# A change to a kernel

A Trainium2 kernel in Tile. Each change is traced through the code before it is run; then its result is given, and at the end why.

## The inputs

The reference program's inputs, by name, type and shape:

~~~text
x: float32 [64, 32, 256]
ctx_1024: float32 [64, 257, 256]
L0_xattn_Wq: float32 [256, 256]
L0_xattn_bq: float32 [256]
L0_xattn_Wk: float32 [256, 256]
L0_xattn_bk: float32 [256]
L0_xattn_Wv: float32 [256, 256]
L0_xattn_bv: float32 [256]
L0_xattn_Wo: float32 [256, 256]
L0_xattn_bo: float32 [256]
L0_attn_Wqkv: float32 [256, 768]
L0_attn_bqkv: float32 [768]
L0_attn_Wout: float32 [256, 256]
L0_attn_bout: float32 [256]
L0_attn_Wgate: float32 [256, 256]
L0_attn_bgate: float32 [256]
L0_attn_pos_bias: float32 [40, 16]
L0_ffn_w_gate: float32 [768, 256]
L0_ffn_w_up: float32 [768, 256]
L0_ffn_w_down: float32 [256, 768]
L1_xattn_Wq: float32 [256, 256]
L1_xattn_bq: float32 [256]
L1_xattn_Wk: float32 [256, 256]
L1_xattn_bk: float32 [256]
L1_xattn_Wv: float32 [256, 256]
L1_xattn_bv: float32 [256]
L1_xattn_Wo: float32 [256, 256]
L1_xattn_bo: float32 [256]
L1_attn_Wqkv: float32 [256, 768]
L1_attn_bqkv: float32 [768]
L1_attn_W1p: float32 [256, 64]
L1_attn_W2p: float32 [256, 64]
L1_attn_plucker_scale: float32 [16]
L1_attn_Wout: float32 [256, 256]
L1_attn_bout: float32 [256]
L1_ffn_w1_w: float32 [1024, 256]
L1_ffn_w1_s: float32 [1024]
L1_ffn_w2_w: float32 [1024, 256]
L1_ffn_w2_s: float32 [1024]
L1_ffn_h1_w: float32 [1024, 1024]
L1_ffn_h1_s: float32 [1024]
L1_ffn_h2_w: float32 [1024, 1024]
L1_ffn_h2_s: float32 [1024]
L1_ffn_w3_w: float32 [256, 1024]
L1_ffn_w3_s: float32 [256]
~~~

## The kernel

This version passes the check below. Parts that the changes do not touch are left out, as marked.

~~~python
from contextlib import ExitStack
import numpy as np
import concourse.bass as bass
import concourse.tile as tile
from concourse import bass_isa, mybir
from concourse._compat import with_exitstack
from concourse.masks import make_identity
F32 = mybir.dt.float32
AF = mybir.ActivationFunctionType
ALU = mybir.AluOpType
AX = mybir.AxisListType
PSUM = bass.MemoryType.PSUM
B, L, D, S = 64, 32, 256, 257
H, HD = 16, 16
NT = B * L
P = 128
NTILE = NT // P
NST = NTILE // 4
ST = 4 * P
CH = 86
F0 = 768
F1 = 1024
# ... lines 23 to 26 left out
_COLS = {}
_n = 0
for _name, _w in (
    ("x0_bq", 2), ("x0_bk", 2), ("a0_bq", 2), ("a0_bk", 2), ("a0_bg", 2),
    ("x1_bq", 2), ("x1_bk", 2), ("a1_bq", 2), ("a1_bk", 2), ("plk", 1),
    ("w1_s", 8), ("w2_s", 8), ("h1_s", 8), ("h2_s", 8),
):
    _COLS[_name] = (_n, _n + _w)
    _n += _w
NCOL = _n
_ROWS = {n: i for i, n in enumerate(
    ("x0_bv", "x0_bo", "a0_bv", "a0_bo", "x1_bv", "x1_bo", "a1_bv", "a1_bo", "w3_s"))}
NROW = len(_ROWS)
M_H8, M_H16, M_CAUSAL, M_BATCH, M_J = 0, 8, 24, 56, 60
NMASK = M_J + 96
def bc(ap, axis, n):
    a = ap.unsqueeze(axis)
    shape = list(a.shape)
    shape[axis] = n
    return a.to_broadcast(shape)
@with_exitstack
def tile_perceiver(ctx: ExitStack, tc: tile.TileContext, d: dict, out: bass.AP):
# ... lines 49 to 62 stand in the diff
        nc.sync.dma_start(x[:, 4 * st : 4 * st + 4, :], x_view[:, 4 * st : 4 * st + 4, :])
    cols = const.tile([P, NCOL], F32, tag="cols", name="cols")
    nc.scalar.dma_start(cols, d["cols"])
    masks = const.tile([P, NMASK], F32, tag="masks", name="masks")
    nc.scalar.dma_start(masks, d["masks"])
    rows = const.tile([P, NROW, D], F32, tag="rows", name="rows")
    nc.scalar.dma_start(
        rows.rearrange("p r e -> p (r e)"), d["rows"].partition_broadcast(P)
    )
    posb = const.tile([P, H, L], F32, tag="posb", name="posb")
    nc.scalar.dma_start(posb.rearrange("p h s -> p (h s)"), d["posb"])
    ident = const.tile([P, P], F32, tag="ident", name="ident")
    make_identity(nc, ident)
    eps = const.tile([P, 1], F32, tag="eps", name="eps")
    nc.gpsimd.memset(eps, EPS)
    def col(name, i=0):
        a = _COLS[name][0] + i
        return cols[:, a : a + 1]
    def row(name):
        return rows[:, _ROWS[name], :]
    h8 = masks[:, M_H8 : M_H8 + 8]
    h16 = masks[:96, M_H16 : M_H16 + 16]
# ... lines 85 to 92 stand in the diff
    def load_w(pool, name, n, kt=2):
        w = pool.tile([P, kt, n], F32, tag=name, name=name)
        nc.sync.dma_start(w, d[name].rearrange("(k p) n -> p k n", p=P))
        return w
    def ln_stats(t0, n, tag):
        st6 = small.tile([P, n, 6], F32, tag=f"st6{tag}", name="st6", bufs=1)
        mv = small.tile([P, n, 2], F32, tag=f"mv{tag}", name="mv", bufs=2)
        for i in range(n):
            nc.vector.bn_stats(st6[:, i, :], x[:, t0 + i, :])
            nc.vector.bn_aggr(mv[:, i, :], st6[:, i, :])
        std = small.tile([P, n], F32, tag=f"std{tag}", name="std", bufs=1)
        nc.scalar.activation(std, mv[:, :, 1], AF.Sqrt, bias=eps)
        rstd = small.tile([P, n], F32, tag=f"rstd{tag}", name="rstd", bufs=2)
        nc.vector.reciprocal(rstd, std)
        return mv, rstd
    def ln_transposed(pool, t0, stats, i0, dst):
        mv, rstd = stats
        xns = []
        for i in range(4):
            xn = pool.tile([P, D], F32, tag="xn", name="xn", bufs=4)
            nc.vector.tensor_scalar(
                xn, x[:, t0 + i, :], mv[:, i0 + i, 0:1], rstd[:, i0 + i : i0 + i + 1],
                ALU.subtract, ALU.mult,
# ... lines 116 to 122 stand in the diff
                )
            nc.scalar.copy(dst[:, k, :], pt)
    def proj_T(w, c0, src, i):
        pm = mm_bank(i)
        for k in range(2):
            nc.tensor.matmul(
                pm, lhsT=w[:, k, c0 : c0 + P], rhs=src[:, k, :], start=(k == 0), stop=(k == 1)
            )
        return pm
    def proj_qk(pool, w, c0, src, bias, tag):
        o = pool.tile([P, 2, ST], F32, tag=tag, name=tag, bufs=2)
        for m in range(2):
# ... lines 135 to 152 stand in the diff
        qb = pool.tile([P, 2, 4, 8, L], F32, tag=tag, name=tag, bufs=2)
        for m in range(2):
            nc.vector.tensor_tensor(
                qb[:, m],
                bc(aT[:, m, i * P : (i + 1) * P].rearrange("p (b l) -> p b l", b=4), 2, 8),
                bc(bc(h8, 1, 4), 3, L),
# ... lines 159 to 193 stand in the diff
        on = pool.tile([P, H, HD], F32, tag="on", name="on", bufs=2)
# ... lines 195 to 201 stand in the diff
                on.rearrange("p h e -> p (h e)")[:, k * P : (k + 1) * P],
                ident,
            )
        oT = pool.tile([P, 2, P], F32, tag="oT", name="oT", bufs=2)
        pt2 = pt[:, : 2 * P].rearrange("p (k n) -> p k n", k=2)
        if gate is None:
            nc.scalar.copy(oT, pt2)
# ... lines 209 to 243 stand in the diff
                if next(gen, going) is going:
# ... lines 245 to 256 stand in the diff
    def add_row(st, name):
# ... lines 258 to 271 stand in the diff
        nc.sync.dma_start(cT[:, :, :ST], c_view[:, :, :ST])
        x0_wq = load_w(wp, "x0_wq", D)
        x0_wv = load_w(wp, "x0_wv", D)
        x0_wo = load_w(wp, "x0_wo", D)
        for st in range(1, NST):
            nc.sync.dma_start(cT[:, :, st * ST : (st + 1) * ST], c_view[:, :, st * ST : (st + 1) * ST])
# ... lines 278 to 329 stand in the diff
        wdnT = wp.tile([P, NF, D], F32, tag="wdnT", name="wdnT")
        def round_(t):
            nc.vector.tensor_scalar(t, t, MAGIC, MAGIC, ALU.add, ALU.subtract)
        with tc.tile_pool(name="deq", bufs=1) as pool:
            for name, dst, no, ni in (
                ("f0_up", wupT, F0, D), ("f0_gt", wgtT, F0, D), ("f0_dn", wdnT, D, F0),
            ):
                a = no // P
                w = pool.tile([P, a, ni], F32, tag="w", name="w", bufs=2)
                nc.sync.dma_start(w, d[name].rearrange("(a p) i -> p a i", p=P))
                nb = a * ni // 32
                wb = w.rearrange("p a (n e) -> p (a n) e", e=32)
                s = pool.tile([P, nb], F32, tag="s", name="s", bufs=2)
                nc.vector.tensor_reduce(s, wb, AX.X, ALU.max, apply_absolute_value=True)
                nc.vector.tensor_scalar(s, s, 1.0 / 7.0, 1e-12, ALU.mult, ALU.max)
                rs = pool.tile([P, nb], F32, tag="rs", name="rs", bufs=2)
                nc.vector.reciprocal(rs, s)
                nc.vector.tensor_tensor(wb, wb, bc(rs, 2, 32), ALU.mult)
                round_(wb)
# ... lines 349 to 355 stand in the diff
                            pt[:, n * P : (n + 1) * P], w[:, j, k * P : (k + 1) * P], ident
                        )
                    nc.scalar.copy(dst[:, k, j0 * P : (j0 + 2) * P], pt[:, : 2 * P])
        with tc.tile_pool(name="f0", bufs=1) as pool:
            def scale_of(mx, tag):
                m1 = small.tile([P, 1], F32, tag="m1", name="m1")
                nc.vector.tensor_reduce(m1, mx, AX.X, ALU.max)
                m2 = small.tile([P, 1], F32, tag="m2", name="m2")
                nc.gpsimd.partition_all_reduce(m2, m1, P, bass_isa.ReduceOp.max)
                s = small.tile([P, 1], F32, tag=f"s{tag}", name="s", bufs=1)
                nc.vector.tensor_scalar(s, m2, 1.0 / QMAX, 1e-12, ALU.mult, ALU.max)
                r = small.tile([P, 1], F32, tag=f"r{tag}", name="r", bufs=1)
                nc.vector.reciprocal(r, s)
                return s, r
            def qdq(t, sr, eng):
                s, r = sr
                eng.tensor_scalar(t, t, r, MAGIC, ALU.mult, ALU.add)
                eng.tensor_scalar(t, t, MAGIC, s, ALU.subtract, ALU.mult)
            xT = pool.tile([P, 2, NST, ST], F32, tag="xT", name="xT")
            mx = small.tile([P, 2 * NST], F32, tag="mx_x", name="mx_x", bufs=1)
            stats = ln_stats(0, NTILE, "all")
            for st in range(NST):
                ln_transposed(pool, 4 * st, stats, 4 * st, xT[:, :, st, :])
                for k in range(2):
                    nc.vector.tensor_reduce(
                        mx[:, 2 * st + k : 2 * st + k + 1], xT[:, k, st, :], AX.X, ALU.max,
                        apply_absolute_value=True,
                    )
            sr = scale_of(mx, "x")
            for st in range(NST):
                qdq(xT[:, :, st, :], sr, nc.vector)
# ... lines 387 to 389 left out
            for w, t, tag in ((wgtT, g, "g"), (wupT, u, "u")):
                mx = small.tile([P, NF], F32, tag=f"mx_{tag}", name="mx", bufs=1)
                for m in range(NF):
                    for n in range(NST):
                        pm = mm_bank(n)
                        for k in range(2):
                            nc.tensor.matmul(
                                pm, lhsT=w[:, k, m * P : (m + 1) * P], rhs=xT[:, k, n, :],
                                start=(k == 0), stop=(k == 1),
                            )
                        nc.scalar.copy(t[:, m, n * ST : (n + 1) * ST], pm)
                    nc.vector.tensor_reduce(
                        mx[:, m : m + 1], t[:, m, :], AX.X, ALU.max, apply_absolute_value=True
                    )
                srs.append(scale_of(mx, tag))
            mx = small.tile([P, NF, 2], F32, tag="mx_h", name="mx_h", bufs=1)
            HT = NT // 2
            for m in range(NF):
                for n in range(2):
# ... lines 409 to 412 left out
                    nc.vector.tensor_scalar(sg, sg, 65536.0, 65535.0, ALU.mult, ALU.min)
                    round_(sg)
                    nc.vector.scalar_tensor_tensor(
                        gm, sg, 1.0 / 65536.0, gm, ALU.mult, ALU.mult
                    )
                    nc.vector.tensor_reduce(
                        mx[:, m, n : n + 1], gm, AX.X, ALU.max, apply_absolute_value=True
                    )
                qdq(u[:, m, :], srs[1], nc.gpsimd)
            sr = scale_of(mx.rearrange("p m n -> p (m n)"), "h")
            mx = small.tile([P, NF], F32, tag="mx_o", name="mx_o", bufs=1)
            for m in range(NF):
                qdq(g[:, m, :], sr, nc.vector)
                nc.vector.tensor_tensor(u[:, m, :], g[:, m, :], u[:, m, :], ALU.mult)
                nc.vector.tensor_reduce(
                    mx[:, m : m + 1], u[:, m, :], AX.X, ALU.max, apply_absolute_value=True
                )
            sr = scale_of(mx, "o")
# ... lines 431 to 437 stand in the diff
                            start=(m == 0), stop=(m == NF - 1),
                        )
                    nc.vector.tensor_tensor(x[:, t, :], po[:, :D], x[:, t, :], ALU.add)
    w_f1a = ctx.enter_context(tc.tile_pool(name="w_f1a", bufs=1))
    ctx_v = d["ctxT"].rearrange("(k p) b s -> p k b s", p=P)
    with tc.tile_pool(name="x1", bufs=1) as pool:
        vbs = []
        for n in range(3):
            vb = pool.tile([CH, 3, H, 17], F32, tag=f"vb{n}", name=f"vb{n}")
            nc.gpsimd.memset(vb[:, :, :, HD : HD + 1], 1.0)
            vbs.append(vb)
        cts = {}
        def load_ctx(b2):
            if b2 < B // 2:
                cts[b2] = pool.tile([P, 2, 2, S], F32, tag="ct", name="ct", bufs=4)
                for k in range(2):
                    nc.sync.dma_start(cts[b2][:, k], ctx_v[:, k, 2 * b2 : 2 * b2 + 2, :])
        for b2 in range(3):
# ... lines 456 to 469 stand in the diff
                        start=(k == 0), stop=(k == 1),
                    )
                nc.scalar.activation(kb[:, m, :], pm[:, :S], AF.Identity, bias=col("x1_bk", m))
# ... lines 473 to 479 stand in the diff
                        start=(k == 0), stop=(k == 1),
                    )
                nc.vector.tensor_tensor(
                    vb[:r, c, :, 0:HD],
                    pm[:r, :D].rearrange("p (h e) -> p h e", h=H),
                    row("x1_bv")[:r].rearrange("p (h e) -> p h e", h=H),
                    ALU.add,
# ... lines 487 to 493 stand in the diff
                    lhsT=qb[:, gr // 2, j, hs : hs + 4, :].rearrange("p h l -> p (h l)"),
                    rhs=kb[:, gr // 2, :],
                    start=True, stop=True,
                )
                nm = small.tile([P, 1], F32, tag="nm", name="nm", bufs=4)
                nc.vector.tensor_reduce(nm, ps[:, :S], AX.X, ALU.max, negate=True)
                nc.scalar.activation(pe[:, gr, :], ps[:, :S], AF.Exp, bias=nm)
            return pe, vb
        def weigh(b, pe, vb, ot):
            j = b % 4
# ... lines 504 to 510 stand in the diff
                    )
                dst = pT[:r, c].rearrange("p g n -> p (g n)")
                if c == 1:
# ... lines 514 to 520 stand in the diff
                    nc.tensor.matmul(
                        po[:, gr * 68 : (gr + 1) * 68],
                        lhsT=pT[:r, c, gr, :],
                        rhs=vb[:r, c, 4 * gr : 4 * gr + 4, :].rearrange("p h e -> p (h e)"),
                        start=(c == 0), stop=(c == 2),
                    )
            pv = po[:, : 4 * 68].rearrange("p (g h e) -> p g h e", g=4, h=4)
            for hh in range(4):
                nc.vector.tensor_copy(
                    ot[j * L : (j + 1) * L, :, hh, :], pv[hh * L : (hh + 1) * L, :, hh, :]
                )
        def close(t, ot):
            on = normalize(pool, ot.rearrange("p g h e -> p (g h) e"))
            yield
            yield from out_proj(pool, t, on, x1_wo)
        stats = ln_stats(0, NTILE, "all")
        def queries(st):
            xT = pool.tile([P, 2, ST], F32, tag="xT", name="xT", bufs=2)
            ln_transposed(pool, 4 * st, stats, 4 * st, xT)
            add_row(st, "x1_bo")
            return proj_qk(pool, x1_wq, 0, xT, "x1_bq", "qT")
        pending, closing = None, iter(())
        qT = queries(0)
        for t in range(NTILE):
            qb = spread(pool, qT, t % 4, "qb")
            ot = pool.tile([P, 4, 4, 17], F32, tag="ot", name="ot", bufs=2)
            for j in range(4):
                b = 4 * t + j
                if b % 2 == 0:
                    load_ctx(b // 2 + 3)
                pe, vb = attend(b, qb)
                next(closing, None)
                if pending is not None:
                    weigh(*pending)
                    if j == 0:
                        closing = close(t - 1, pending[3])
                pending = (b, pe, vb, ot)
            if t % 4 == 3 and t + 1 < NTILE:
                qT = queries(t // 4 + 1)
# ... lines 560 to 572 stand in the diff
                        pm[:, i * P : (i + 1) * P], lhsT=xT[:, k, i * P : (i + 1) * P],
                        rhs=a1_wp[:, k, :], start=(k == 0), stop=(k == 1),
                    )
            pm4 = pm.rearrange("p (i c) -> p i c", i=4)
            nc.scalar.copy(p1, pm4[:, :, 0:64])
            nc.scalar.copy(p2, pm4[:, :, 64:128])
            a = p1.rearrange("p i (h c) -> p (i h) c", c=4)
            b = p2.rearrange("p i (h c) -> p (i h) c", c=4)
            ln = pool.tile([P, NP, 6], F32, tag="ln", name="ln")
            tmp = pool.tile([P, NP, 6], F32, tag="lt", name="lt")
            c0 = 0
            for f in range(3):
                n = 3 - f
                fa = a[:, :, f : f + 1].to_broadcast([P, NP, n])
                fb = b[:, :, f : f + 1].to_broadcast([P, NP, n])
                sl = slice(c0, c0 + n)
                nc.vector.tensor_tensor(ln[:, :, sl], b[:, :, f + 1 : 4], fa, ALU.mult)
                nc.vector.tensor_tensor(tmp[:, :, sl], a[:, :, f + 1 : 4], fb, ALU.mult)
                c0 += n
            nc.vector.tensor_tensor(ln, ln, tmp, ALU.subtract)
            nc.vector.tensor_tensor(tmp, ln, ln, ALU.mult)
            ss = pool.tile([P, NP], F32, tag="ss", name="ss", bufs=2)
            nc.vector.tensor_reduce(ss, tmp, AX.X, ALU.add)
            nc.vector.tensor_scalar(ss, ss, 1e-24, None, ALU.max)
            nc.scalar.activation(ss, ss, AF.Sqrt)
            rn = pool.tile([P, NP], F32, tag="rn", name="rn", bufs=2)
# ... lines 599 to 637 stand in the diff
        out_v = out.rearrange("(t p) e -> p t e", p=P)
        for st in range(NST):
            xT = pool.tile([P, 2, ST], F32, tag="xT", name="xT", bufs=2)
            ln_transposed(pool, 4 * st, stats, 4 * st, xT)
            h = pool.tile([P, MF, ST], F32, tag="h", name="h")
            for m in range(MF):
                pa = proj_T(f1_w1, m * P, xT, 0)
                sl = pool.tile([P, ST], F32, tag="sl", name="sl", bufs=2)
                nc.scalar.activation(sl, pa, AF.Silu, scale=col("w1_s", m))
                pb = proj_T(f1_w2, m * P, xT, 1)
                nc.vector.scalar_tensor_tensor(
                    h[:, m, :], pb, col("w2_s", m), sl, ALU.mult, ALU.mult
                )
            for w, s, tag in ((f1_h1, "h1_s", "h1"), (f1_h2, "h2_s", "h2")):
                hn = pool.tile([P, MF, ST], F32, tag=tag, name=tag)
                for m in range(MF):
                    pm = mm_bank(m)
                    for k in range(MF):
                        nc.tensor.matmul(
                            pm, lhsT=w[:, k, m * P : (m + 1) * P], rhs=h[:, k, :],
                            start=(k == 0), stop=(k == MF - 1),
                        )
                    nc.scalar.activation(hn[:, m, :], pm, AF.Gelu, scale=col(s, m))
# ... lines 661 to 667 stand in the diff
                        start=(k == 0), stop=(k == MF - 1),
                    )
                y = pool.tile([P, D], F32, tag="y", name="y", bufs=3)
                nc.vector.tensor_tensor(y, po[:, :D], row("w3_s"), ALU.mult)
                nc.vector.tensor_tensor(y, y, x[:, t, :], ALU.add)
                nc.sync.dma_start(out_v[:, t, :], y)
def _masks():
    m = np.zeros((P, NMASK), np.float32)
    p = np.arange(P)
    m[p, M_H8 + p // HD] = 0.25
    m[p[:96], M_H16 + p[:96] // 6] = 1.0
    m[:, M_CAUSAL : M_CAUSAL + L] = np.where(np.arange(L)[None] <= (p % L)[:, None], 0.0, NEG)
    m[p, M_BATCH + p // L] = 1.0
    for c, sign in enumerate((1.0, -1.0, 1.0, 1.0, -1.0, 1.0)):
        for h in range(H):
            m[6 * h + c, M_J + 6 * h + 5 - c] = sign
    return m
def _layout(a):
    T = np.ascontiguousarray
    x0, a0, f0 = (lambda n: a["L0_xattn_" + n]), (lambda n: a["L0_attn_" + n]), (lambda n: a["L0_ffn_" + n])
    x1, a1, f1 = (lambda n: a["L1_xattn_" + n]), (lambda n: a["L1_attn_" + n]), (lambda n: a["L1_ffn_" + n])
    ctx = a["ctx_1024"]
    plk = np.zeros((P, 1), np.float32)
    plk[:96, 0] = np.repeat(a1("plucker_scale"), 6)
    parts = {
        "x0_bq": x0("bq"), "x0_bk": x0("bk"),
        "a0_bq": a0("bqkv")[:D], "a0_bk": a0("bqkv")[D : 2 * D], "a0_bg": a0("bgate"),
        "x1_bq": x1("bq"), "x1_bk": x1("bk"),
        "a1_bq": a1("bqkv")[:D], "a1_bk": a1("bqkv")[D : 2 * D],
        "w1_s": f1("w1_s"), "w2_s": f1("w2_s"), "h1_s": f1("h1_s"), "h2_s": f1("h2_s"),
    }
    cols = [plk if n == "plk" else parts[n].reshape(-1, P).T for n in _COLS]
    rows = {
        "x0_bv": x0("bv"), "x0_bo": x0("bo"), "a0_bv": a0("bqkv")[2 * D :], "a0_bo": a0("bout"),
        "x1_bv": x1("bv"), "x1_bo": x1("bo"), "a1_bv": a1("bqkv")[2 * D :], "a1_bo": a1("bout"),
        "w3_s": f1("w3_s"),
    }
    off = np.maximum(np.arange(P)[:, None] % L - np.arange(L)[None], 0)
    posb = a0("pos_bias")[off].transpose(0, 2, 1).reshape(P, H * L)
    return {
        "x": a["x"].reshape(NT, D),
        "ctxT": T(ctx.transpose(2, 0, 1)),
        "ctx32T": T(ctx[:, :L].transpose(2, 0, 1)).reshape(D, NT),
        "cols": T(np.concatenate(cols, axis=1)),
        "rows": T(np.concatenate([rows[n] for n in _ROWS])),
        "masks": _masks(),
        "posb": T(posb),
        "x0_wq": T(x0("Wq").T), "x0_wk": T(x0("Wk").T), "x0_wv": T(x0("Wv").T), "x0_wo": T(x0("Wo").T),
        "a0_wqkv": a0("Wqkv"), "a0_wg": a0("Wgate"), "a0_wo": a0("Wout"),
        "f0_up": f0("w_up"), "f0_gt": f0("w_gate"), "f0_dn": f0("w_down"),
        "x1_wq": T(x1("Wq").T), "x1_wk": T(x1("Wk").T), "x1_wv": T(x1("Wv").T), "x1_wo": T(x1("Wo").T),
        "a1_wqkv": a1("Wqkv"), "a1_wp": T(np.concatenate([a1("W1p"), a1("W2p")], axis=1)),
        "a1_wo": a1("Wout"),
        "f1_w1": T(f1("w1_w").T), "f1_w2": T(f1("w2_w").T), "f1_h1": T(f1("h1_w").T),
        "f1_h2": T(f1("h2_w").T), "f1_w3": T(f1("w3_w").T),
    }
def kernel(**inputs):
    import concourse.bacc as _bacc
    from concourse.bass_utils import run_bass_kernel_spmd as _run
    nc = _bacc.Bacc("TRN2", target_bir_lowering=False, num_devices=1)
    arrays, aps = {}, {}
    for name, a in _layout({k: np.asarray(v) for k, v in inputs.items()}).items():
# ... lines 730 to 738 left out
    return np.asarray(r.results[0]["out_0_dram"]).reshape(B, L, D)
~~~

## The check

Each version is built for the chip and then run in the instruction-level simulator with its race detector on. The run must end, and the outputs must be finite and agree with the reference within bounds. A version can fail by a data race, a semaphore race, a deadlock, NaN or inf, wrong values, a read of memory that it has not written, or a refusal by the build. The simulator fills memory that was never written with NaN and refuses most reads of bytes that still belong to an earlier tile. Tile gives a tile its slot at its first write; tiles of one tag take their slots in the order in which the code first writes them, while other ready work may be reordered; a deadlock over slots is found when the kernel is built. The race detector takes semaphore waits and drains, with what follows from them, as order. Queue order serves between TensorE's matmuls and transposes, except in the row-tile case below; on another engine it does not order a compute instruction's write after an earlier compute instruction's read, whatever the distance. It also counts as data races, when nothing orders them, two engines on one PSUM bank and 32-partition quadrant, reads included; two matmuls from different row tiles of one tiling mode into one bank and quadrant; and two Pool instructions in which different Q7 cores both read or both write the same 16 partitions, the cores being counted from each operand's start partition. A wait on an engine's compute instruction covers its earlier compute instructions. Most reads of SBUF or PSUM bytes last written under another tensor's name are refused, padding included.

## Change 1, to the kernel above

~~~diff
--- before.py
+++ after.py
@@ -49,14 +49,15 @@
     nc = tc.nc
     const = ctx.enter_context(tc.tile_pool(name="const", bufs=1))
     small = ctx.enter_context(tc.tile_pool(name="small", bufs=3))
-    psT = ctx.enter_context(tc.tile_pool(name="psT", bufs=2, space=PSUM))
-    psP = ctx.enter_context(tc.tile_pool(name="psP", bufs=2, space=PSUM))
-    psS = ctx.enter_context(tc.tile_pool(name="psS", bufs=2, space=PSUM))
-    psO = ctx.enter_context(tc.tile_pool(name="psO", bufs=2, space=PSUM))
-    def bank(pool, tag):
-        return pool.tile([P, 512], F32, tag=tag, name=tag)
+    ps = {}
+    def psum_plan(stack, **bufs):
+        ps.clear()
+        for tag, n in bufs.items():
+            ps[tag] = stack.enter_context(tc.tile_pool(name=f"ps_{tag}", bufs=n, space=PSUM))
+    def bank(tag):
+        return ps[tag].tile([P, 512], F32, tag=tag, name=tag)
     def mm_bank(i):
-        return bank(psP, "mm") if i % 2 == 0 else bank(psS, "sc")
+        return bank("mm") if i % 2 == 0 or "sc" not in ps else bank("sc")
     x = const.tile([P, NTILE, D], F32, tag="x", name="x")
     x_view = d["x"].rearrange("(t p) e -> p t e", p=P)
     for st in range(NST):
@@ -85,8 +86,22 @@
     causal = masks[:, M_CAUSAL : M_CAUSAL + L]
     bmask = masks[:, M_BATCH : M_BATCH + 4]
     jmat = masks[:96, M_J : M_J + 96]
-    nc.vector.tensor_tensor(posb, posb, bc(causal, 1, H), ALU.add)
-    mask0 = bc(causal, 1, H)
+    posb2 = const.tile([P, 2, 2, 2, 4, L], F32, tag="posb2", name="posb2")
+    posr = posb.rearrange("p (m r h) s -> p m r h s", m=2, r=2)
+    for i2 in range(2):
+        for m in range(2):
+            for r in range(2):
+                nc.vector.tensor_tensor(posb2[:, r, i2, m], posr[:, m, r], bc(causal, 1, 4), ALU.add)
+    posb2 = posb2.rearrange("p r i m h s -> p (r i m h) s")
+    mask0 = bc(causal, 1, 32)
+    h4 = const.tile([P, 4], F32, tag="h4", name="h4")
+    nc.vector.tensor_tensor(h4, h8[:, 0:4], h8[:, 4:8], ALU.add)
+    bias_of_head = {}
+    for _b in ("x0_bk", "a0_bk", "a1_bk"):
+        bh = const.tile([P, 2, 4], F32, tag=f"bh_{_b}", name=f"bh_{_b}")
+        c0 = _COLS[_b][0]
+        nc.vector.tensor_tensor(bh, bc(cols[:, c0 : c0 + 2], 2, 4), bc(h4, 1, 2), ALU.mult)
+        bias_of_head[_b] = bh
     half_bg = const.tile([P, 2], F32, tag="half_bg", name="half_bg")
     a = _COLS["a0_bg"][0]
     nc.vector.tensor_scalar(half_bg, cols[:, a : a + 2], 0.5, None, ALU.mult)
@@ -116,7 +131,7 @@
             )
             xns.append(xn)
         for k in range(2):
-            pt = bank(psT, "tr")
+            pt = bank("tr" if "tr" in ps else "mm")
             for i in range(4):
                 nc.tensor.transpose(
                     pt[:, i * P : (i + 1) * P], xns[i][:, k * P : (k + 1) * P], ident
@@ -135,18 +150,40 @@
             pm = proj_T(w, c0 + m * P, src, m)
             nc.scalar.activation(o[:, m, :], pm, AF.Identity, bias=col(bias, m))
         return o
-    def proj_v(w, c0, src, bias, va):
-        for i in range(4):
-            pm = mm_bank(i)
-            for k in range(2):
-                nc.tensor.matmul(
-                    pm[:, :D], lhsT=src[:, k, i * P : (i + 1) * P], rhs=w[:, k, c0 : c0 + D],
-                    start=(k == 0), stop=(k == 1),
-                )
+    def proj_k_spread(pool, w, c0, src, bias):
+        kb = pool.tile([P, 2, 16, 4, L], F32, tag="kb", name="kb", bufs=2)
+        bh = bias_of_head[bias]
+        for m in range(2):
+            pm = proj_T(w, c0 + m * P, src, 0)
+            for h in range(4):
+                nc.scalar.activation(
+                    kb[:, m, :, h, :],
+                    pm.rearrange("p (b l) -> p b l", l=L),
+                    AF.Identity,
+                    bias=bh[:, m, h : h + 1],
+                    scale=h4[:, h : h + 1],
+                )
+        return kb
+    def row2(pool, name):
+        r2 = pool.tile([P, 2, D], F32, tag="row2", name="row2", bufs=1)
+        nc.gpsimd.tensor_copy(r2, bc(row(name), 1, 2))
+        return r2
+    def proj_v(w, c0, src, r2, vz):
+        for p2 in range(2):
+            pm = bank("mm")
+            for i2 in range(2):
+                i = 2 * p2 + i2
+                for k in range(2):
+                    nc.tensor.matmul(
+                        pm[:, i2 * D : (i2 + 1) * D],
+                        lhsT=src[:, k, i * P : (i + 1) * P],
+                        rhs=w[:, k, c0 : c0 + D],
+                        start=(k == 0), stop=(k == 1),
+                    )
             nc.vector.tensor_tensor(
-                va[:, i, :, 0:HD],
-                pm[:, :D].rearrange("p (h e) -> p h e", h=H),
-                row(bias).rearrange("p (h e) -> p h e", h=H),
+                vz[:, 2 * p2 : 2 * p2 + 2].rearrange("p i q c e -> p (i q) c e")[:, :, 0:3:2, :],
+                pm.rearrange("p (q c e) -> p q c e", c=2, e=HD),
+                r2.rearrange("p i (q c e) -> p (i q) c e", c=2, e=HD),
                 ALU.add,
             )
     def spread(pool, aT, i, tag):
@@ -159,35 +196,100 @@
                 ALU.mult,
             )
         return qb
-    def causal_scores(pool, qT, kT, i, mask, extra=None):
-        kb = spread(pool, kT, i, "kb")
-        ps = bank(psS, "sc")
+    def pair_scores(qT, kb, ip, extra=None):
+        sc = ps["sc2"].tile([P, 2, 512], F32, tag="sc2", name="sc2")
+        for i2 in range(2):
+            i = 2 * ip + i2
+            c0 = i2 * 256
+            if extra is not None:
+                lT, jbs = extra
+                jb = jbs[i2].rearrange("p b (m r h) s -> p b r m (h s)", m=2, r=2)
+                for b in range(4):
+                    at = i * P + b * L
+                    for r in range(2):
+                        nc.tensor.matmul(
+                            sc[b * L : (b + 1) * L, r, c0 : c0 + 256],
+                            lhsT=lT[:, at : at + L],
+                            rhs=jb[:, b, r],
+                            start=True, stop=False,
+                        )
+            for m in range(2):
+                for b in range(4):
+                    at = i * P + b * L
+                    for r in range(2):
+                        rs = slice(64 * r, 64 * r + 64)
+                        nc.tensor.matmul(
+                            sc[b * L : (b + 1) * L, r, c0 + m * P : c0 + (m + 1) * P],
+                            lhsT=qT[rs, m, at : at + L],
+                            rhs=kb[rs, m, 4 * i + b].rearrange("p h s -> p (h s)"),
+                            start=extra is None, stop=extra is None or m == 1,
+                        )
+        return sc
+    def pair_weights(pool, sc, mask):
+        sm = pool.tile([P, 32, L], F32, tag="sm", name="sm", bufs=2)
+        nc.vector.tensor_tensor(
+            sm, sc.rearrange("p r (x s) -> p (r x) s", s=L), mask, ALU.add
+        )
+        mx = small.tile([P, 32], F32, tag="mx", name="mx")
+        nc.vector.tensor_reduce(mx, sm, AX.X, ALU.max)
+        nc.vector.tensor_tensor(sm, sm, bc(mx, 2, L), ALU.subtract)
+        pe = sm
+        nc.scalar.activation(pe, sm, AF.Exp)
+        yield
+        sums = small.tile([P, 32], F32, tag="sums", name="sums")
+        nc.vector.tensor_reduce(sums, pe, AX.X, ALU.add)
+        rec = small.tile([P, 32], F32, tag="rec2", name="rec2")
+        nc.vector.reciprocal(rec, sums)
+        nc.vector.tensor_tensor(pe, pe, bc(rec, 2, L), ALU.mult)
+        pt = pool.tile([P, 32, L], F32, tag="pt", name="pt", bufs=1)
+        nc.vector.transpose(
+            pt.rearrange("p x l -> p (x l)"), pe.rearrange("p x l -> p (x l)")
+        )
+        pb = pool.tile([P, 32, 4, L], F32, tag="pb", name="pb", bufs=2)
         for b in range(4):
-            at = i * P + b * L
-            rs = slice(b * L, (b + 1) * L)
-            if extra is not None:
-                lT, jb = extra
-                nc.tensor.matmul(
-                    ps[rs, :],
-                    lhsT=lT[:, at : at + L],
-                    rhs=jb[:, b].rearrange("p h s -> p (h s)"),
-                    start=True, stop=False,
-                )
+            nc.scalar.activation(pb[:, :, b, :], pt, AF.Copy, scale=bmask[:, b : b + 1])
+        yield pb
+    def pair_out(pool, t, ip, pb, vz, w, gate=None):
+        po = bank("o")
+        for i2 in range(2):
+            for m in range(2):
+                for h2 in range(2):
+                    for j in range(4):
+                        h8 = 2 * j + h2
+                        nc.tensor.matmul(
+                            po[32 * j : 32 * j + 32, i2 * 256 + m * P : i2 * 256 + (m + 1) * P],
+                            lhsT=vz[:, 2 * ip + i2, 4 * m + j, h2 : h2 + 2, :].rearrange(
+                                "p c e -> p (c e)"
+                            ),
+                            rhs=pb[:, (h8 // 4) * 16 + i2 * 8 + m * 4 + h8 % 4].rearrange(
+                                "p b l -> p (b l)"
+                            ),
+                            start=(h2 == 0), stop=(h2 == 1),
+                        )
+        oT = pool.tile([P, 2, 2, P], F32, tag="oT2", name="oT2", bufs=2)
+        if gate is None:
+            nc.scalar.copy(oT, po.rearrange("p (i m n) -> p i m n", i=2, m=2))
+        else:
+            nc.vector.tensor_tensor(
+                oT, po.rearrange("p (i m n) -> p i m n", i=2, m=2),
+                gate.rearrange("p m (i n) -> p i m n", i=2), ALU.mult,
+            )
+        yield
+        py = bank("o")
+        for i2 in range(2):
             for m in range(2):
                 nc.tensor.matmul(
-                    ps[rs, m * 256 : (m + 1) * 256],
-                    lhsT=qT[:, m, at : at + L],
-                    rhs=kb[:, m, b].rearrange("p h s -> p (h s)"),
-                    start=extra is None, stop=extra is None or m == 1,
-                )
-        sm = pool.tile([P, H, L], F32, tag="sm", name="sm", bufs=2)
-        nc.vector.tensor_tensor(sm, ps.rearrange("p (h s) -> p h s", h=H), mask, ALU.add)
-        mx = small.tile([P, H], F32, tag="mx", name="mx")
-        nc.vector.tensor_reduce(mx, sm, AX.X, ALU.max)
-        nc.vector.tensor_tensor(sm, sm, bc(mx, 2, L), ALU.subtract)
-        pe = pool.tile([P, H * L], F32, tag="pe", name="pe", bufs=2)
-        nc.scalar.activation(pe, sm.rearrange("p h s -> p (h s)"), AF.Exp)
-        return pe
+                    py[:, i2 * D : (i2 + 1) * D], lhsT=oT[:, i2, m, :], rhs=w[:, m, :],
+                    start=(m == 0), stop=(m == 1),
+                )
+        xs = x[:, t : t + 2, :]
+        nc.vector.tensor_tensor(xs, py.rearrange("p (i e) -> p i e", i=2), xs, ALU.add)
+    def pair(pool, st, ip, qT, kb, vz, mask, w, gate=None, extra=None):
+        sc = pair_scores(qT, kb, ip, extra)
+        pb = None
+        for pb in pair_weights(pool, sc, mask):
+            yield
+        yield from pair_out(pool, 4 * st + 2 * ip, ip, pb, vz, w, gate)
     def normalize(pool, o17):
         rec = small.tile([P, H], F32, tag="rec", name="rec")
         nc.vector.reciprocal(rec, o17[:, :, HD])
@@ -195,7 +297,7 @@
         nc.vector.tensor_tensor(on, o17[:, :, 0:HD], bc(rec, 2, HD), ALU.mult)
         return on
     def out_proj(pool, t, on, w, gate=None):
-        pt = bank(psT, "tr")
+        pt = bank("tr")
         for k in range(2):
             nc.tensor.transpose(
                 pt[:, k * P : (k + 1) * P],
@@ -209,35 +311,13 @@
         else:
             nc.vector.tensor_tensor(oT, pt2, gate, ALU.mult)
         yield
-        po = bank(psO, "o")
+        po = bank("o")
         for k in range(2):
             nc.tensor.matmul(
                 po[:, :D], lhsT=oT[:, k, :], rhs=w[:, k, :], start=(k == 0), stop=(k == 1)
             )
         nc.vector.tensor_tensor(x[:, t, :], po[:, :D], x[:, t, :], ALU.add)
-    def causal_out(pool, t, pe, va, i, w, gate=None):
-        pt = pool.tile([P, H * L], F32, tag="pt", name="pt", bufs=2)
-        nc.vector.transpose(pt, pe)
-        pb = pool.tile([P, H, 4, L], F32, tag="pb", name="pb", bufs=2)
-        nc.vector.tensor_tensor(
-            pb,
-            bc(pt.rearrange("p (h l) -> p h l", h=H), 2, 4),
-            bc(bc(bmask, 1, H), 3, L),
-            ALU.mult,
-        )
-        yield
-        po = bank(psO, "o")
-        for h in range(H):
-            nc.tensor.matmul(
-                po[:, h * 17 : (h + 1) * 17],
-                lhsT=pb[:, h].rearrange("p b l -> p (b l)"),
-                rhs=va[:, i, h, :],
-                start=True, stop=True,
-            )
-        on = normalize(pool, po[:, : H * 17].rearrange("p (h e) -> p h e", h=H))
-        yield
-        yield from out_proj(pool, t, on, w, gate)
-    def tile_pipeline(prelude, tile_):
+    def pair_pipeline(prelude, pair_):
         going = []
         def step():
             for gen in list(going):
@@ -245,12 +325,11 @@
                     going.remove(gen)
         now = prelude(0)
         for st in range(NST):
-            for i in range(4):
-                gen = tile_(st, i, now)
+            for ip in range(2):
+                going.append(pair_(st, ip, now))
                 step()
-                if i == 1 and st + 1 < NST:
+                if ip == 0 and st + 1 < NST:
                     ahead = prelude(st + 1)
-                going.append(gen)
             now = ahead
         while going:
             step()
@@ -258,14 +337,18 @@
         xs = x[:, 4 * st : 4 * st + 4, :]
         nc.gpsimd.tensor_tensor(xs, xs, bc(row(name), 1, 4), ALU.add)
     def value_tiles(pool):
-        vas = []
+        vzs = []
         for n in range(2):
-            va = pool.tile([P, 4, H, 17], F32, tag=f"va{n}", name=f"va{n}", bufs=1)
-            nc.gpsimd.memset(va[:, :, :, HD : HD + 1], 1.0)
-            vas.append(va)
-        return vas
-    w_l1 = ctx.enter_context(tc.tile_pool(name="w_l1", bufs=1))
-    with tc.tile_pool(name="w_l0", bufs=1) as wp, tc.tile_pool(name="l0", bufs=1) as pool:
+            vz = pool.tile([P, 4, 8, 3, HD], F32, tag=f"vz{n}", name=f"vz{n}", bufs=1)
+            nc.gpsimd.memset(vz, 0.0)
+            vzs.append(vz)
+        return vzs
+    with (
+        ExitStack() as psx,
+        tc.tile_pool(name="w_l0", bufs=1) as wp,
+        tc.tile_pool(name="l0", bufs=1) as pool,
+    ):
+        psum_plan(psx, mm=2, o=2, sc2=2)
         x0_wk = load_w(wp, "x0_wk", D)
         cT = wp.tile([P, 2, NT], F32, tag="cT", name="cT")
         c_view = d["ctx32T"].rearrange("(k p) n -> p k n", p=P)
@@ -278,52 +361,56 @@
         a0_wqkv = load_w(wp, "a0_wqkv", 3 * D)
         a0_wg = load_w(wp, "a0_wg", D)
         a0_wo = load_w(wp, "a0_wo", D)
-        x1_wq = load_w(w_l1, "x1_wq", D)
-        x1_wk = load_w(w_l1, "x1_wk", D)
-        x1_wv = load_w(w_l1, "x1_wv", D)
-        x1_wo = load_w(w_l1, "x1_wo", D)
-        a1_wqkv = load_w(w_l1, "a1_wqkv", 3 * D)
-        a1_wp = load_w(w_l1, "a1_wp", P)
-        a1_wo = load_w(w_l1, "a1_wo", D)
-        vas = value_tiles(pool)
+        vzs = value_tiles(pool)
         stats = ln_stats(0, NTILE, "all")
-        def prelude_x0(st):
+        r2 = row2(pool, "x0_bv")
+        def prelude_x0(st, r2=r2):
             xT = pool.tile([P, 2, ST], F32, tag="xT", name="xT", bufs=2)
             ln_transposed(pool, 4 * st, stats, 4 * st, xT)
             add_row(st, "x0_bo")
             cs = cT[:, :, st * ST : (st + 1) * ST]
-            kT = proj_qk(pool, x0_wk, 0, cs, "x0_bk", "kT")
+            kb = proj_k_spread(pool, x0_wk, 0, cs, "x0_bk")
             qT = proj_qk(pool, x0_wq, 0, xT, "x0_bq", "qT")
-            proj_v(x0_wv, 0, cs, "x0_bv", vas[st % 2])
-            return kT, qT
-        def tile_x0(st, i, pre):
-            kT, qT = pre
-            pe = causal_scores(pool, qT, kT, i, mask0)
-            return causal_out(pool, 4 * st + i, pe, vas[st % 2], i, x0_wo)
-        tile_pipeline(prelude_x0, tile_x0)
-        def prelude_a0(st):
+            proj_v(x0_wv, 0, cs, r2, vzs[st % 2])
+            return kb, qT
+        def pair_x0(st, ip, pre):
+            kb, qT = pre
+            return pair(pool, st, ip, qT, kb, vzs[st % 2], mask0, x0_wo)
+        pair_pipeline(prelude_x0, pair_x0)
+        r2 = row2(pool, "a0_bv")
+        def prelude_a0(st, r2=r2):
             xT = pool.tile([P, 2, ST], F32, tag="xT", name="xT", bufs=2)
             ln_transposed(pool, 4 * st, ln_stats(4 * st, 4, "st"), 0, xT)
             add_row(st, "a0_bo")
-            kT = proj_qk(pool, a0_wqkv, D, xT, "a0_bk", "kT")
+            kb = proj_k_spread(pool, a0_wqkv, D, xT, "a0_bk")
             qT = proj_qk(pool, a0_wqkv, 0, xT, "a0_bq", "qT")
-            gate = pool.tile([P, 2, ST], F32, tag="gate", name="gate", bufs=3)
+            gate = pool.tile([P, 2, ST], F32, tag="gate", name="gate", bufs=2)
             for m in range(2):
                 pm = proj_T(a0_wg, m * P, xT, m)
                 nc.scalar.activation(
                     gate[:, m, :], pm, AF.Tanh, bias=half_bg[:, m : m + 1], scale=0.5
                 )
             nc.vector.tensor_scalar(gate, gate, 0.5, 0.5, ALU.mult, ALU.add)
-            proj_v(a0_wqkv, 2 * D, xT, "a0_bv", vas[st % 2])
-            return kT, qT, gate
-        def tile_a0(st, i, pre):
-            kT, qT, gate = pre
-            pe = causal_scores(pool, qT, kT, i, posb)
-            return causal_out(
-                pool, 4 * st + i, pe, vas[st % 2], i, a0_wo, gate[:, :, i * P : (i + 1) * P]
+            proj_v(a0_wqkv, 2 * D, xT, r2, vzs[st % 2])
+            return kb, qT, gate
+        def pair_a0(st, ip, pre):
+            kb, qT, gate = pre
+            return pair(
+                pool, st, ip, qT, kb, vzs[st % 2], posb2, a0_wo,
+                gate[:, :, ip * 2 * P : (ip + 1) * 2 * P],
             )
-        tile_pipeline(prelude_a0, tile_a0)
+        pair_pipeline(prelude_a0, pair_a0)
+    w_l1 = ctx.enter_context(tc.tile_pool(name="w_l1", bufs=1))
+    x1_wq = load_w(w_l1, "x1_wq", D)
+    x1_wk = load_w(w_l1, "x1_wk", D)
+    x1_wv = load_w(w_l1, "x1_wv", D)
+    x1_wo = load_w(w_l1, "x1_wo", D)
+    a1_wqkv = load_w(w_l1, "a1_wqkv", 3 * D)
+    a1_wp = load_w(w_l1, "a1_wp", P)
+    a1_wo = load_w(w_l1, "a1_wo", D)
     NF = F0 // P
+    ps4 = ExitStack()
+    psum_plan(ps4, tr=2, mm=2, sc=2, o=2)
     with tc.tile_pool(name="w_f0", bufs=1) as wp:
         wupT = wp.tile([P, 2, F0], F32, tag="wupT", name="wupT")
         wgtT = wp.tile([P, 2, F0], F32, tag="wgtT", name="wgtT")
@@ -349,7 +436,7 @@
                 nc.vector.tensor_tensor(wb, wb, bc(s, 2, 32), ALU.mult)
                 blocks = [(k, j) for k in range(ni // P) for j in range(a)]
                 for n0 in range(0, len(blocks), 2):
-                    pt = bank(psT, "tr")
+                    pt = bank("tr")
                     k, j0 = blocks[n0]
                     for n, (_, j) in enumerate(blocks[n0 : n0 + 2]):
                         nc.tensor.transpose(
@@ -431,7 +518,7 @@
             for n in range(NST):
                 qdq(u[:, :, n * ST : (n + 1) * ST], sr, nc.vector)
                 for t in range(4 * n, 4 * n + 4):
-                    po = bank(psO, "o")
+                    po = bank("o")
                     for m in range(NF):
                         nc.tensor.matmul(
                             po[:, :D], lhsT=u[:, m, t * P : (t + 1) * P], rhs=wdnT[:, m, :],
@@ -456,14 +543,13 @@
             load_ctx(b2)
         f1_w1 = load_w(w_f1a, "f1_w1", F1)
         f1_w2 = load_w(w_f1a, "f1_w2", F1)
-        f1_h1 = load_w(w_f1a, "f1_h1", F1, kt=8)
         rows_of = [CH, CH, S - 2 * CH]
         def attend(b, qb):
             j = b % 4
             ct = cts[b // 2][:, :, b % 2, :]
             kb = pool.tile([P, 2, S], F32, tag="kb", name="kb", bufs=2)
             for m in range(2):
-                pm = bank(psP, "mm")
+                pm = bank("mm")
                 for k in range(2):
                     nc.tensor.matmul(
                         pm[:, :S], lhsT=x1_wk[:, k, m * P : (m + 1) * P], rhs=ct[:, k, :],
@@ -473,7 +559,7 @@
             vb = vbs[b % 3]
             for c in range(3):
                 r = rows_of[c]
-                pm = bank(psP, "mm")
+                pm = bank("mm")
                 for k in range(2):
                     nc.tensor.matmul(
                         pm[:r, :D], lhsT=ct[:, k, c * CH : c * CH + r], rhs=x1_wv[:, k, :],
@@ -487,7 +573,7 @@
                 )
             pe = pool.tile([P, 4, S], F32, tag="pe", name="pe", bufs=2)
             for gr in range(4):
-                ps = bank(psS, "sc")
+                ps = bank("sc")
                 hs = 4 * (gr % 2)
                 nc.tensor.matmul(
                     ps[:, :S],
@@ -504,7 +590,7 @@
             pT = pool.tile([CH, 3, 4, P], F32, tag="pT", name="pT", bufs=2)
             for c in range(3):
                 r = rows_of[c]
-                pt = bank(psT, "tr")
+                pt = bank("tr")
                 for gr in range(4):
                     nc.tensor.transpose(
                         pt[:r, gr * P : (gr + 1) * P], pe[:, gr, c * CH : c * CH + r], ident
@@ -514,7 +600,7 @@
                     nc.vector.tensor_copy(dst, pt[:r, :])
                 else:
                     nc.scalar.copy(dst, pt[:r, :])
-            po = bank(psO, "o")
+            po = bank("o")
             for gr in range(4):
                 for c in range(3):
                     r = rows_of[c]
@@ -560,13 +646,15 @@
         weigh(*pending)
         for _ in close(NTILE - 1, ot):
             pass
-    with tc.tile_pool(name="a1", bufs=1) as pool:
-        vas = value_tiles(pool)
+    ps4.close()
+    with ExitStack() as psx, tc.tile_pool(name="a1", bufs=1) as pool:
+        psum_plan(psx, mm=2, o=2, sc2=2)
+        vzs = value_tiles(pool)
         NP = 4 * H
         def lines_of(st, xT):
             p1 = pool.tile([P, 4, 64], F32, tag="p1", name="p1")
             p2 = pool.tile([P, 4, 64], F32, tag="p2", name="p2")
-            pm = bank(psP, "mm")
+            pm = bank("mm")
             for i in range(4):
                 for k in range(2):
                     nc.tensor.matmul(
@@ -599,39 +687,44 @@
             nc.vector.reciprocal(rn, ss)
             nc.vector.tensor_tensor(ln, ln, bc(rn, 2, 6), ALU.mult)
             lf = ln.rearrange("p (i h) c -> p i (h c)", i=4)
-            pt = bank(psT, "tr")
+            pt = bank("mm")
             for i in range(4):
                 nc.tensor.transpose(pt[:96, i * P : (i + 1) * P], lf[:, i, :], ident)
-            lT = pool.tile([96, ST], F32, tag="lT", name="lT", bufs=2)
+            lT = pool.tile([96, ST], F32, tag="lT", name="lT", bufs=1)
             nc.scalar.copy(lT, pt[:96, :])
-            pj = bank(psP, "mm")
+            pj = bank("mm")
             nc.tensor.matmul(pj[:96, :], lhsT=jmat, rhs=lT, start=True, stop=True)
-            jT = pool.tile([96, ST], F32, tag="jT", name="jT", bufs=2)
+            jT = pool.tile([96, ST], F32, tag="jT", name="jT", bufs=1)
             nc.scalar.activation(jT, pj[:96, :], AF.Copy, scale=col("plk")[:96])
             return lT, jT
-        def prelude_a1(st):
+        r2 = row2(pool, "a1_bv")
+        def prelude_a1(st, r2=r2):
             xT = pool.tile([P, 2, ST], F32, tag="xT", name="xT")
             ln_transposed(pool, 4 * st, ln_stats(4 * st, 4, "st"), 0, xT)
             add_row(st, "a1_bo")
             lT, jT = lines_of(st, xT)
-            kT = proj_qk(pool, a1_wqkv, D, xT, "a1_bk", "kT")
+            kb = proj_k_spread(pool, a1_wqkv, D, xT, "a1_bk")
             qT = proj_qk(pool, a1_wqkv, 0, xT, "a1_bq", "qT")
-            proj_v(a1_wqkv, 2 * D, xT, "a1_bv", vas[st % 2])
-            return kT, qT, lT, jT
-        def tile_a1(st, i, pre):
-            kT, qT, lT, jT = pre
-            jb = pool.tile([96, 4, H, L], F32, tag="jb", name="jb", bufs=2)
-            nc.gpsimd.tensor_tensor(
-                jb,
-                bc(jT[:, i * P : (i + 1) * P].rearrange("p (b l) -> p b l", b=4), 2, H),
-                bc(bc(h16, 1, 4), 3, L),
-                ALU.mult,
-            )
-            pe = causal_scores(pool, qT, kT, i, mask0, (lT, jb))
-            return causal_out(pool, 4 * st + i, pe, vas[st % 2], i, a1_wo)
-        tile_pipeline(prelude_a1, tile_a1)
+            proj_v(a1_wqkv, 2 * D, xT, r2, vzs[st % 2])
+            return kb, qT, lT, jT
+        def pair_a1(st, ip, pre):
+            kb, qT, lT, jT = pre
+            jbs = []
+            for i in (2 * ip, 2 * ip + 1):
+                jb = pool.tile([96, 4, H, L], F32, tag="jb", name="jb", bufs=2)
+                nc.gpsimd.tensor_tensor(
+                    jb,
+                    bc(jT[:, i * P : (i + 1) * P].rearrange("p (b l) -> p b l", b=4), 2, H),
+                    bc(bc(h16, 1, 4), 3, L),
+                    ALU.mult,
+                )
+                jbs.append(jb)
+            yield from pair(pool, st, ip, qT, kb, vzs[st % 2], mask0, a1_wo, extra=(lT, jbs))
+        pair_pipeline(prelude_a1, pair_a1)
     MF = F1 // P
+    psum_plan(ctx, tr=2, mm=2, sc=2, o=2)
     with tc.tile_pool(name="w_f1b", bufs=1) as wp, tc.tile_pool(name="f1", bufs=1) as pool:
+        f1_h1 = load_w(wp, "f1_h1", F1, kt=8)
         f1_h2 = load_w(wp, "f1_h2", F1, kt=8)
         f1_w3 = load_w(wp, "f1_w3", D, kt=8)
         stats = ln_stats(0, NTILE, "all")
@@ -661,7 +754,7 @@
                 h = hn
             for i in range(4):
                 t = 4 * st + i
-                po = bank(psO, "o")
+                po = bank("o")
                 for k in range(MF):
                     nc.tensor.matmul(
                         po[:, :D], lhsT=h[:, k, i * P : (i + 1) * P], rhs=f1_w3[:, k, :],
~~~

### Trace

**Step 1. The diff, hunk by hunk.**
- PSUM: fixed pools become `psum_plan`, with tags `mm`, `o`, `sc2` (a two-bank tile) or `tr`, `mm`, `sc`, `o`.
- Constants: `posb2` (4096 B), `h4`, three `bh_*` tiles, and `mask0` over 32 groups.
- `proj_k_spread` writes `kb` [P,2,16,4,L], bufs 2. `row2` is new. `proj_v` writes `vz` in pairs of tiles.
- `pair_scores`, `pair_weights`, `pair_out` and `pair` replace `causal_scores` and `causal_out`.
- `pair_pipeline` appends before `step()` and calls `prelude(st + 1)` at `ip == 0`.
- `value_tiles` makes two zeroed `vz` tiles.
- In l0, `gate` goes from bufs 3 to 2. `w_l1` loads move after l0.
- a1: `lT` and `jT` go to bufs 1, with a pair generator. `f1_h1` moves to `w_f1b`.

**Step 2. PSUM space.** `mm=2, o=2, sc2=2` takes 2 + 2 + 4 = 8 banks. The other plan takes 2 × 4 = 8. `ps4.close()` precedes the a1 plan, and `psx` closes before the next plan. The PSUM pools fit.

**Step 3. Do row tiles share a bank in `pair_scores`?** `rs = slice(64 * r, 64 * r + 64)` starts at row 0 or 64, and the output is `sc[..., r, ...]`. Row tile 0 writes bank 0 and row tile 64 writes bank 1. The extra matmul reads 96 rows from partition 0, which is another tiling mode, and TensorE queue order holds there. With `extra`, the i2=0 group is complete before the i2=1 `start=True` clears that bank's bits. No partial sum is lost.

**Step 4. Head layout.** Score column c0 + m·128 + h·32 + s in bank r gives group index r·16 + i2·8 + m·4 + h. `pair_out` reads `(h8 // 4) * 16 + i2 * 8 + m * 4 + h8 % 4`, which agrees. `posb2[:, r, i2, m]` takes `posr[:, m, r]`, also in agreement. `h4` holds 0.25 where (p//16)%4 = h, so scale `h4` with bias `bh` gives 0.25·(k + bias). In `vz`, slots 0 and 2 hold the even and odd heads and slot 1 is zero. h2=0 fills rows 0–15 of a quadrant and h2=1 rows 16–31. The layout is correct.

**Step 5. Operands.** The extra `rhs=jb[:, b, r]` is [96,2,128] against an output of [32,256]: 256 elements each. Whether the builder wants equal ranks is not printed. `activation` with a [P,1] scale is a documented operand form. No Pool instruction touches PSUM.

**Step 6. SBUF in f1, in bytes, rounded to 32.** const: 16384+224+640+9216+2048+512+32+32+4096+32+96 = 33312. w_l1: 8192+6144+1024+2048 = 17408. w_f1a: 16384. w_f1b: 32768+32768+8192 = 73728. f1: h, h1, h2 49152, xT 8192, xn 4096, sl 4096, y 3072 = 68608. small: about 3264. The sum is 212704, and the Trainium skill's SBUF page leaves 224 − 16, about 208 KiB (about 212800). It fits by about 100 B. The a1 stage sums to about 209632 and fits as well.

**Step 7. What does each `next` of `pair` run?** First (S1): scores, max, exp, up to the bare `yield` in `pair_weights`. Second (S2): sums, transpose, `pb`, `yield pb`. Third (S3): `pair_weights` ends and `pair_out` runs its `po` matmuls and `oT`. Fourth (S4): `py` and the add into x.

**Step 8. Pipeline by hand.** Let g0, g1 be the pairs of st=0, and g2, g3 those of st=1.
- `prelude(0)`.
- st=0, ip=0: g0 S1, then `prelude(1)`.
- st=0, ip=1: g0 S2, g1 S1.
- st=1, ip=0: g0 S3, g1 S2, g2 S1, then `prelude(2)`.
- st=1, ip=1: g0 S4, g1 S3, g2 S2, g3 S1.

Is g1 finished with st=0's buffers when `prelude(2)` is traced? `kb(0)` and `qT(0)` were last read in g1 S1, so yes for those. `vzs[0]` is read in g1 S3, after `prelude(2)` has executed `proj_v(..., vzs[st % 2])` with st=2. `vzs[0]` is one persistent tile, so dependencies follow trace order. g1 S3 therefore reads super-tile 2's values where it needs those of tiles 2 and 3. By itself that gives finite wrong values in x0, a0 and a1.

**Step 9. Does `gate` bufs=2 meet the same lateness?** In `prelude_a0(2)` the third gate is first written by `nc.scalar.activation(gate[:, m, :], pm, AF.Tanh, ...)`. gate(0) and gate(1) hold both slots. gate(0)'s last reader is g1 S3's multiply `oT, po..., gate...`, traced later. Reordering could save this only if g1 S3 did not depend on `prelude(2)`.
- g1 S3's `po` matmuls read `vzs[0]`, written by `prelude(2)`'s `proj_v`, which is a read-after-write.
- That `proj_v` takes `pm = bank("mm")`. Without `sc` in the plan, `mm_bank` gives `mm` for both values of m, so the order of `mm` tiles is: gate m=0, gate m=1, v p2=0, v p2=1.
- With 2 slots, v p2=0 needs the bank of gate m=0 or of gate m=1, each released only after the Tanh that reads it.
- Both Tanhs wait for a gate slot.

The cycle closes: Tanhs of gate(2) → release of gate(0) → g1 S3 → `proj_v(2)` → bank of gate m=0 or m=1 → the same Tanhs. The other slot does not help: gate(1) is read by g3 S3, which follows `prelude(3)`'s write of `vzs[1]`, behind further `mm` tiles.

**Step 10. `lT`, `jT` at bufs 1.** lT(1) is written in `prelude_a1(1)`, before g1 S1 reads lT(0) in trace order. g1 S1 needs `sc2`, `jb`, `kb(0)` and `qT(0)`, none of which comes from `prelude(1)`, so it can be scheduled first. This one resolves by reordering.

**Step 11. Other tags.** `pb` bufs 2: g0's is read in S3 before g2 S2 writes a third. `sc2`, `sm` and `oT2` likewise stay within two. `row2` bufs 1: the a0 write waits for the last x0 `proj_v`, traced earlier. None of these stalls.

**Step 12. Weighing.** Two faults follow from one lateness. The overwrite of `vzs[0]` is certain but shows only in a run. The slot cycle of `gate` in a0 holds on every schedule and is found when the kernel is built, so it is met first. The forecast is a deadlock over slots, with wrong values behind it.

Verdict before the run: it deadlocks (chance of passing: 4 in 100).

### Result

The version deadlocked.

~~~text
DeadlockException: Deadlock detected!
Tile gate_1548 (needed by I-1552, InstActivation from kernel.py::390) is waiting for a slot of tag 'gate' (without tag= or offset=, a tile's tag is its name) of pool 'l0' (bufs=2); all of that tag's slots are held by gate_1208, gate_1329.
Tile mm_1558 (needed by I-1559, InstMatmult from kernel.py::177) is waiting for a slot of tag 'mm' (without tag= or offset=, a tile's tag is its name) of pool 'ps_mm' (bufs=2); all of that tag's slots are held by mm_1549, mm_1553.
Tile pb_1710 (needed by I-1711, InstActivation from kernel.py::250) is waiting for a slot of tag 'pb' (without tag= or offset=, a tile's tag is its name) of pool 'l0' (bufs=2); all of that tag's slots are held by pb_1444, pb_1618.
Tile pt_1882 (needed by I-1883, InstStreamTranspose from kernel.py::245) is waiting for a slot of tag 'pt' (without tag= or offset=, a tile's tag is its name) of pool 'l0' (bufs=1); all of that tag's slots are held by pt_1708.
If the tiles on a line above must be live at the same time, raise bufs= for their tag or give some of them another tag.
  line 829, in kernel: with tile.TileContext(nc) as tc:
~~~

## Trying a fix

Steps 8 and 9 found it: gate_1548 is the third gate, gate_1208 and gate_1329 the first two, and mm_1558 waits behind mm_1549 and mm_1553. A repair must trace g1 S3 before `prelude(2)`; moving the call also saves `vzs[0]`, which more gate slots would not.

~~~diff
--- before.py
+++ after.py
@@ -329,5 +329,5 @@
                 going.append(pair_(st, ip, now))
                 step()
-                if ip == 0 and st + 1 < NST:
+                if ip == 1 and st + 1 < NST:
                     ahead = prelude(st + 1)
             now = ahead
~~~

At st=1, ip=1 the step now traces g0 S4, g1 S3, g2 S2 and g3 S1 before `prelude(2)`. All reads of gate(0), `vzs[0]`, `kb(0)` and `qT(0)` come earlier, and `lT`, `jT` are read before their next write. The same holds for every later super-tile and in x0 and a1. No tile or space is added. What remains is a value error or race not reached so far, and the thin margin in f1, about 100 B. Chance of passing: 88 in 100.

The patched version passed the check.

The run confirms that the moved call closes the slot cycle and leaves no fault that the check finds; the patched version was not run on a chip. It cures the fault and gives up one step of look-ahead. "must trace g1 S3" is too strong: in l0, a third `gate` slot with a third `vz` tile would also do. In a1 a third `vz` tile would exceed the limit of about 208 KiB. Dropping the pause at `yield pb` would also trace g1's reads of `vzs[0]` and gate(0) before `prelude(2)`. The third `gate` slot with a third `vz` tile was not run.

## Why change 1 failed

The rule that decides the case: a tag's slot is free again only once its tile's last reader is done, so that reader may not depend on what waits for the slot, unless another slot of the tag can come free. The check's text gives the rule that slots go in order of first write; the rule on release is inferred, and the message's list of held slots fits it. In the kernel before the change, the values were read in the step before the prelude. The gate was read later, in `out_proj`, and `bufs=3` covered that.

On a chip. The build stops while the instructions are being ordered, so no program exists and nothing reaches a chip.

The trace in hindsight. The forecast was right, by the right cause. Step 9 decided it, resting on the call count of steps 7 and 8. One closing phrase is false as an outcome: step 11 says "None of these stalls", yet a `pb` tile is listed as waiting. So is a `pt` tile, whose tag step 11 does not examine. Their slots are no separate cause, since the patched version keeps both counts and passes. It also keeps every tile size, which bears out step 6's finding that the space suffices. Step 10's claim that `lT` and `jT` at one slot resolve by reordering stays open: the patched version keeps one slot but traces `prelude_a1(1)` after g1 S1, so it no longer needs that reordering. The second fault, the early overwrite of `vzs[0]`, was never run by itself; the patched version does not have it.

To carry over. When a per-tile generator pipeline is recut, count the `next` calls up to each read of a buffer that the look-ahead prelude writes. A tag cut to two slots needs its last reader traced before the prelude two stages on, unless that reader depends on nothing that waits for the slot. A persistent ping-pong tile needs it without exception, because its dependencies follow trace order.
